# A change to a kernel

A Trainium2 kernel in raw Bass. Each change is traced through the code before it is run; then its result is given, and at the end why.

## The reference

~~~python
import numpy as np
import jax
import jax.numpy as jnp
def _softmax(x, axis=-1):
    return jax.nn.softmax(x, axis=axis)
def _gelu(x):
    return jax.nn.gelu(x, approximate=True)
def _silu(x):
    return jax.nn.silu(x)
def _sigmoid(x):
    return jax.nn.sigmoid(x)
def _layernorm(x, axis=-1, eps=1e-05):
    m = jnp.mean(x, axis=axis, keepdims=True)
    v = jnp.var(x, axis=axis, keepdims=True)
    return (x - m) / jnp.sqrt(v + eps)
def _scatter_add(tgt, idx, src, axis=0):
    return tgt.at[idx].add(src)
def _segment_sum(src, seg, n):
    return jax.ops.segment_sum(src, seg, n)
kernel_name = 'mk_adj_resnorm_d1_adj_r2_49085e'
def setup_inputs(seed: int=0):
    np.random.seed(seed)
    _w = jnp.asarray
    def _rec_inputs():
        import jax
        import jax.numpy as jnp
        _gk = jax.random.key(seed)
        x = -0.0006008 + 1.001 * jax.random.normal(jax.random.fold_in(_gk, 1), (8192, 128), jnp.float32)
        _a = jax.random.bernoulli(jax.random.fold_in(_gk, 2), 0.000976562, (8192, 8192))
        _a = jnp.logical_or(_a, jnp.eye(8192, dtype=bool))
        _af = _a.astype(jnp.float32)
        _af = _af * jax.random.uniform(jax.random.fold_in(_gk, 3), (8192, 8192), jnp.float32, 0.05, 1)
        adj = _af
        return (x, adj)
    x, adj = _rec_inputs()
    def _L0_gnn_setup():
        import jax, jax.numpy as jnp
        import numpy as np
        N = 5000
        F = 128
        key = jax.random.key(seed)
        k1, k2 = jax.random.split(key)
        x = jax.random.normal(k1, (N, F), dtype=jnp.float32)
        A = jax.random.uniform(k2, (N, N), dtype=jnp.float32)
        W = jnp.ones((F,), dtype=jnp.float32)
        return {'input': x, 'A': A, 'W': W}
    _L0_gnn_all = _L0_gnn_setup()
    _L0_gnn_in = {k: v for k, v in _L0_gnn_all.items() if k in ('W',)}
    del _L0_gnn_all
    return {'x': x, 'adj': adj, 'L0_gnn_W': _L0_gnn_in['W']}
def reference(x, adj, L0_gnn_W):
    import jax
    import jax.numpy as jnp
    def _L0_gnn_ref(input, A, W):
        import jax, jax.numpy as jnp
        import numpy as np
        N = 5000
        F = 128
        hidden = input * W
        return A @ hidden
    x = _layernorm(x + _L0_gnn_ref(x, adj, L0_gnn_W), axis=-1)
    return x
_drawn_inputs = setup_inputs
def setup_inputs(seed=0):
    import zlib
    import numpy as np
    out = dict(_drawn_inputs(seed))
    spreads = {'L0_gnn_W': (1.0, 0.2)}
    factors = {}
    for name, (base, spread) in spreads.items():
        noise = np.random.default_rng([zlib.crc32(name.encode()), seed]).standard_normal(out[name].shape)
        drawn = base * np.exp(spread * noise) if base else spread * noise
        out[name] = jnp.asarray(drawn.astype(out[name].dtype))
    for name, factor in factors.items():
        out[name] = (out[name] * factor).astype(out[name].dtype)
    return out
~~~

## The kernel

This version passes the check below.

~~~python
from contextlib import ExitStack
import concourse.bass as bass
from concourse import mybir
F32 = mybir.dt.float32
F32R = mybir.dt.float32r
ALU = mybir.AluOpType
ACT = mybir.ActivationFunctionType
P = 128
ROWS = 512
CHUNKS = 4
EPS = 1e-5
LINE = 2048
RAW = 8
HI = 3
LO = 3
XRING = 4
RESID = 2
BANKS = 7
FIRST = 6
FINE = 4
HALVED = 20
APART = 10
WARM = (7, 3)
LAST = 3
WEIGH_AFTER = 3
TURN_AFTER = 4
STATS_AFTER = 7
ROOT_AFTER = 9
NORM_AFTER = 10
STORE_AFTER = 18
def tile_at(t, tpg):
    if t < FIRST * tpg:
        return t % FIRST, t // FIRST
    return t // tpg, t % tpg
def resnorm_program(nc, x, head, adj, w, ident, xT, out):
    _, TPG, F = x.shape
    F //= CHUNKS
    TILES = FINE + adj.shape[0]
    GROUPS = TILES // TPG
    BLOCKS = ROWS // P
    assert F == P and GROUPS == TPG and CHUNKS * F == ROWS
    assert FINE <= min(FIRST, RAW) and (FINE + HALVED) % RAW == 0 and FIRST < BANKS
    def last_tile(g):
        return FIRST * (TPG - 1) + g if g < FIRST else (g + 1) * TPG - 1
    def epilogue_from(g):
        if g == 0:
            return last_tile(FIRST - 1)
        return max(last_tile(g), epilogue_from(g - 1) + APART)
    def epilogue_of(t, after):
        return [g for g in range(GROUPS - 1) if epilogue_from(g) + after == t]
    def parts(n):
        return [slice(i * CHUNKS // n, (i + 1) * CHUNKS // n) for i in range(n)]
    def pieces(t):
        return parts(CHUNKS if t < FINE else 2 if t < FINE + HALVED else 1)
    def high_pieces(t):
        return parts(CHUNKS if t < FINE + HALVED else 1)
    def made(t, i=None):
        done = sum(len(pieces(u)) for u in range(min(t, FINE + HALVED))) + max(t - FINE - HALVED, 0)
        return done + (len(pieces(t)) if i is None else i + 1)
    def high_made(t, chunks):
        done = sum(len(high_pieces(u)) for u in range(min(t, FINE + HALVED))) + max(t - FINE - HALVED, 0)
        return done + (chunks.stop if t < FINE + HALVED else 1)
    WHOLE = [(g, 0, BLOCKS) for g in range(GROUPS - 1)]
    HALVES = [(GROUPS - 1, 0, BLOCKS // 2), (GROUPS - 1, BLOCKS // 2, BLOCKS)]
    def unit(g, b0):
        return g + (1 if b0 else 0)
    def last_bank(h):
        return (GROUPS + h) % BANKS
    with ExitStack() as ctx:
        def sb(name, shape, dt=F32, align=LINE):
            return ctx.enter_context(nc.sbuf_tensor(name, shape, dt, align_bytes=align))
        def sem(name):
            return ctx.enter_context(nc.semaphore(name))
        x_sb = sb("x_sb", [P, XRING, CHUNKS * F])
        x_hi = sb("x_hi", [P, TPG, CHUNKS * F], F32R)
        x_lo = sb("x_lo", [P, TPG, CHUNKS * F], F32R)
        raw = sb("raw", [P, RAW, CHUNKS, ROWS])
        a_hi = sb("a_hi", [P, HI, CHUNKS, ROWS], F32R)
        a_lo = sb("a_lo", [P, LO, CHUNKS, ROWS], F32R)
        yT = sb("yT", [P, ROWS])
        x_res = sb("x_res", [P, RESID, ROWS])
        o_sb = sb("o_sb", [P, BLOCKS, F])
        ident_sb = sb("ident_sb", [P, P])
        w_sb = sb("w_sb", [P, 1], align=32)
        stats = sb("stats", [P, BLOCKS, 6], align=32)
        moments = sb("moments", [P, BLOCKS, 2], align=32)
        neg_half = sb("neg_half", [P, BLOCKS], align=32)
        root = sb("root", [P, BLOCKS], align=32)
        rstd0 = sb("rstd0", [P, BLOCKS], align=32)
        newton = sb("newton", [P, BLOCKS], align=32)
        rstd = sb("rstd", [P, BLOCKS], align=32)
        eps = sb("eps", [P, 1], align=32)
        sums = ctx.enter_context(nc.psum_tensor("sums", [P, BANKS, ROWS], F32))
        turned = ctx.enter_context(nc.psum_tensor("turned", [P, BLOCKS * F], F32))
        def half_turned(h):
            return turned if h == 0 else sums[:, last_bank(2)]
        consts_loaded = sem("consts_loaded")
        x_loaded = [sem(f"x_loaded{i}") for i in range(XRING)]
        res_loaded = [sem(f"res_loaded{i}") for i in range(RESID)]
        first_loaded = [[sem(f"first_loaded{t}_{c}") for c in range(CHUNKS)] for t in range(FINE)]
        half_loaded = [[sem(f"half_loaded{s}_{h}") for h in range(2)] for s in range(RAW)]
        tile_loaded = [sem(f"tile_loaded{s}") for s in range(RAW)]
        first_x_loaded = sem("first_x_loaded")
        zeros_made = sem("zeros_made")
        x_hi_made = sem("x_hi_made")
        x_lo_made = sem("x_lo_made")
        hi_made = sem("hi_made")
        lo_made = sem("lo_made")
        tile_used = sem("tile_used")
        weighed = sem("weighed")
        sums_turned = sem("sums_turned")
        eps_made = sem("eps_made")
        half_summed = sem("half_summed")
        half_joined = sem("half_joined")
        stats_made = sem("stats_made")
        moments_made = sem("moments_made")
        neg_half_made = sem("neg_half_made")
        root_made = sem("root_made")
        rstd0_made = sem("rstd0_made")
        newton_made = sem("newton_made")
        rstd_made = sem("rstd_made")
        rows_made = sem("rows_made")
        rows_stored = sem("rows_stored")
        CONSTS = 2 * 16
        def piece_landed(t, i):
            if t < FINE:
                return first_loaded[t][i], 16
            if t < FINE + HALVED:
                return half_loaded[t % RAW][i], 16 * (t // RAW + (0 if t % RAW < FINE else 1))
            return tile_loaded[t % RAW], 16 * ((t - FINE - HALVED) // RAW + 1)
        def hi_of(t, chunks):
            if t < TILES - 2:
                return a_hi[:, t % HI, chunks]
            return (x_lo if t == TILES - 1 else x_hi)[:, 0:CHUNKS][:, chunks]
        def lo_of(t, chunks):
            if t < TILES - 1:
                return a_lo[:, t % LO, chunks]
            return x_lo[:, CHUNKS:2 * CHUNKS][:, chunks]
        block = ctx.enter_context(nc.Block())
        @block.sync
        def _(sp):
            def load_x(k):
                if k >= XRING:
                    sp.wait_ge(x_lo_made, k - XRING + 1)
                fs = slice(F if k == 0 else 0, CHUNKS * F)
                sp.dma_start(x_sb[:, k % XRING, fs], x[:, k, fs]).then_inc(x_loaded[k % XRING], 16)
            def load(t):
                if t >= RAW:
                    sp.wait_ge(lo_made, made(t - RAW))
                for i, cs in enumerate(pieces(t)):
                    landed, _ = piece_landed(t, i)
                    if t >= FINE:
                        sp.dma_start(raw[:, t % RAW, cs], adj[t - FINE, :, cs]).then_inc(landed, 16)
                    elif (t, i) != (0, 0):
                        sp.dma_start(raw[:, t, i], head[t, i]).then_inc(landed, 16)
            def load_residual(g):
                if g >= RESID:
                    sp.wait_ge(weighed, g - RESID + 1)
                sp.dma_start(x_res[:, g % RESID], xT[g]).then_inc(res_loaded[g % RESID], 16)
            def store(g, b0, b1):
                sp.wait_ge(rows_made, g * BLOCKS + b1)
                sp.dma_start(out[g, :, b0:b1], o_sb[:, b0:b1]).then_inc(rows_stored, 16)
            sp.dma_start(x_sb[:, 0, 0:F], x[:, 0, 0:F]).then_inc(first_x_loaded, 16)
            for t in range(TILES):
                g, k = tile_at(t, TPG)
                if g == 0:
                    load_x(k)
                load(t)
                if t == 8 * FIRST:
                    sp.dma_start(w_sb[:, :], w).then_inc(consts_loaded, 16)
                    sp.dma_start(ident_sb[:, :], ident).then_inc(consts_loaded, 16)
                for soon in epilogue_of(t, 0):
                    load_residual(soon)
                if t == TILES - 2 * LAST:
                    load_residual(GROUPS - 1)
                for done in epilogue_of(t, STORE_AFTER):
                    store(*WHOLE[done])
            for done in range(GROUPS - 1):
                if epilogue_from(done) + STORE_AFTER >= TILES:
                    store(*WHOLE[done])
            store(*HALVES[0])
            store(GROUPS - 1, BLOCKS // 2, BLOCKS - 1)
            sp.wait_ge(rows_stored, 16 * (GROUPS + 2))
        @block.scalar
        def _(act):
            def split_x(k):
                fs = slice(F if k == 0 else 0, CHUNKS * F)
                act.wait_ge(x_loaded[k % XRING], 16 * (k // XRING + 1))
                act.activation(x_hi[:, k, fs], x_sb[:, k % XRING, fs], ACT.Copy).then_inc(x_hi_made, 1)
            def split_tile(t):
                if t >= TILES - 2:
                    act.wait_ge(tile_used, (GROUPS - 1) * TPG + 2 * CHUNKS)
                elif t >= HI:
                    act.wait_ge(tile_used, t - HI + 1)
                for i, cs in enumerate(high_pieces(t)):
                    landed, count = piece_landed(t, i * len(pieces(t)) // len(high_pieces(t)))
                    act.wait_ge(landed, count)
                    act.activation(hi_of(t, cs), raw[:, t % RAW, cs], ACT.Copy).then_inc(hi_made, 1)
                    if (t, i) == (0, 0):
                        split_x(0)
            def take_root(g, b0, b1):
                act.wait_ge(moments_made, g * BLOCKS + b1)
                if g and b0 == 0:
                    act.wait_ge(rstd_made, g)
                act.activation(root[:, b0:b1], moments[:, b0:b1, 1], ACT.Sqrt, bias=eps[:, 0:1])\
                   .then_inc(root_made, 1)
            def store(g, b0, b1):
                act.wait_ge(rows_made, g * BLOCKS + b1)
                act.dma_start(out[g, :, b0:b1], o_sb[:, b0:b1]).then_inc(rows_stored, 16)
            act.dma_start(raw[:, 0, 0], head[0, 0]).then_inc(first_loaded[0][0], 16)
            act.activation(root[0:1, 0:1], nc.const_aps.tensor(1.0, (1, 1), F32), ACT.Sqrt)
            act.wait_ge(eps_made, 1)
            act.wait_ge(first_x_loaded, 16)
            act.activation(x_hi[:, 0, 0:F], x_sb[:, 0, 0:F], ACT.Copy).then_inc(x_hi_made, 1)
            for t in range(TILES):
                g, k = tile_at(t, TPG)
                if g == 0 and k > 0:
                    split_x(k)
                split_tile(t)
                for done in epilogue_of(t, ROOT_AFTER):
                    take_root(*WHOLE[done])
            for half in HALVES:
                take_root(*half)
            store(GROUPS - 1, BLOCKS - 1, BLOCKS)
        @block.gpsimd
        def _(pool):
            for k in range(TPG):
                pool.wait_ge(x_hi_made, k + 2)
                if k == TPG - 1:
                    pool.wait_ge(tile_used, 1)
                pool.tensor_tensor(x_lo[:, k], x_sb[:, k % XRING], x_hi[:, k].bitcast(F32), ALU.subtract).then_inc(x_lo_made, 1)
        @block.vector
        def _(vec):
            def split_tile(t):
                if LO <= t < TILES - 1:
                    vec.wait_ge(tile_used, t - LO + 1)
                for i, cs in enumerate(pieces(t)):
                    vec.wait_ge(hi_made, high_made(t, cs))
                    vec.tensor_tensor(lo_of(t, cs), raw[:, t % RAW, cs],
                                      hi_of(t, cs).bitcast(F32), ALU.subtract).then_inc(lo_made, 1)
            def weigh(g):
                vec.wait_ge(tile_used, last_tile(g) + 1 if g < GROUPS - 1 else TILES - LAST)
                vec.wait_ge(res_loaded[g % RESID], 16 * (g // RESID + 1))
                if g:
                    vec.wait_ge(sums_turned, g)
                else:
                    vec.wait_ge(consts_loaded, CONSTS)
                vec.scalar_tensor_tensor(out=yT[:, :], in0=sums[:, g % BANKS], scalar=w_sb[:, 0:1],
                                         in1=x_res[:, g % RESID], op0=ALU.mult, op1=ALU.add)\
                   .then_inc(weighed, 1)
            def join(g, b0, b1):
                h = unit(0, b0)
                vec.wait_ge(half_summed, h + 1)
                vec.wait_ge(weighed, GROUPS)
                vec.scalar_tensor_tensor(out=yT[:, b0 * P:b1 * P], in0=sums[:, last_bank(h), b0 * P:b1 * P],
                                         scalar=w_sb[:, 0:1], in1=yT[:, b0 * P:b1 * P],
                                         op0=ALU.mult, op1=ALU.add).then_inc(half_joined, 1)
            def z_of(g, b):
                return (turned if g < GROUPS - 1 else half_turned(b // (BLOCKS // 2)))[:, b * F:(b + 1) * F]
            def statistics(g, b0, b1):
                for b in range(b0, b1):
                    vec.bn_stats(stats[:, b], z_of(g, b)).then_inc(stats_made, 1)
            def variance(g, b0, b1):
                for b in range(b0, b1):
                    vec.wait_ge(stats_made, g * BLOCKS + b + 1)
                    vec.bn_aggr(moments[:, b], stats[:, b]).then_inc(moments_made, 1)
                vec.wait_ge(moments_made, g * BLOCKS + b1)
                vec.tensor_scalar(neg_half[:, b0:b1], moments[:, b0:b1, 1], -0.5, -0.5 * EPS,
                                  ALU.mult, ALU.add).then_inc(neg_half_made, 1)
            def refine(g, b0, b1):
                u = unit(g, b0)
                vec.wait_ge(root_made, u + 1)
                vec.reciprocal(rstd0[:, b0:b1], root[:, b0:b1]).then_inc(rstd0_made, 1)
                vec.wait_ge(rstd0_made, u + 1)
                vec.wait_ge(neg_half_made, u + 1)
                vec.tensor_tensor(newton[:, b0:b1], neg_half[:, b0:b1], rstd0[:, b0:b1], ALU.mult)\
                   .then_inc(newton_made, 1)
                vec.wait_ge(newton_made, 2 * u + 1)
                vec.tensor_tensor(newton[:, b0:b1], newton[:, b0:b1], rstd0[:, b0:b1], ALU.mult)\
                   .then_inc(newton_made, 1)
                vec.wait_ge(newton_made, 2 * u + 2)
                vec.scalar_tensor_tensor(out=rstd[:, b0:b1], in0=newton[:, b0:b1], scalar=1.5,
                                         in1=rstd0[:, b0:b1], op0=ALU.add, op1=ALU.mult)\
                   .then_inc(rstd_made, 1)
            def rows(g, b0, b1):
                vec.wait_ge(rstd_made, unit(g, b0) + 1)
                if g:
                    vec.wait_ge(rows_stored, 16 * g)
                for b in range(b0, b1):
                    vec.tensor_scalar(o_sb[:, b], z_of(g, b), moments[:, b, 0:1], rstd[:, b:b + 1],
                                      ALU.subtract, ALU.mult).then_inc(rows_made, 1)
            vec.memset(x_lo[:, TPG - 1].bitcast(F32), 0.0).then_inc(zeros_made, 1)
            vec.memset(eps[:, :], EPS).then_inc(eps_made, 1)
            for t in range(TILES):
                split_tile(t)
                for done in epilogue_of(t, WEIGH_AFTER):
                    weigh(done)
                for done in epilogue_of(t, STATS_AFTER):
                    vec.wait_ge(sums_turned, done + 1)
                    statistics(done, 0, BLOCKS // 2)
                for done in epilogue_of(t, STATS_AFTER + 1):
                    statistics(done, BLOCKS // 2, BLOCKS)
                    variance(*WHOLE[done])
                for done in epilogue_of(t, NORM_AFTER):
                    refine(*WHOLE[done])
                for done in epilogue_of(t, NORM_AFTER + 1):
                    rows(*WHOLE[done])
            first, second = HALVES
            weigh(GROUPS - 1)
            join(*first)
            vec.wait_ge(sums_turned, unit(*first[:2]) + 1)
            statistics(*first)
            variance(*first)
            refine(*first)
            rows(*first)
            join(*second)
            vec.wait_ge(sums_turned, unit(*second[:2]) + 1)
            statistics(*second)
            variance(*second)
            refine(*second)
            rows(*second)
        @block.tensor
        def _(pe):
            def zeros(n):
                for _ in range(n):
                    pe.matmul(sums[:, BANKS - 1], x_lo[:, TPG - 1, 0:P], x_lo[:, TPG - 1], start=True, stop=True)
            def products(t):
                g, k = tile_at(t, TPG)
                bank = g % BANKS
                final = last_tile(g) if g < GROUPS - 1 else TILES - LAST - 1
                if g == 0 and k > 0:
                    pe.wait_ge(x_hi_made, k + 2)
                if k == 0 and g >= BANKS:
                    pe.wait_ge(weighed, g - BANKS + 1)
                def high(chunks):
                    for c in range(chunks.start, chunks.stop):
                        pe.matmul(sums[:, bank], x_hi[:, k, c * F:(c + 1) * F], hi_of(t, c),
                                  start=(k == 0 and c == 0), stop=False)
                def low(chunks):
                    for c in range(chunks.start, chunks.stop):
                        mm = pe.matmul(sums[:, bank], x_hi[:, k, c * F:(c + 1) * F], lo_of(t, c),
                                       start=False, stop=(t == final and c == CHUNKS - 1))
                    return mm
                def rest_of_x():
                    if g == 0:
                        pe.wait_ge(x_lo_made, k + 1)
                    for c in range(CHUNKS):
                        mm = pe.matmul(sums[:, bank], x_lo[:, k, c * F:(c + 1) * F], hi_of(t, c),
                                       start=False, stop=False)
                    return mm
                if t < FINE:
                    for i, cs in enumerate(pieces(t)):
                        if t == 0 and i < len(WARM):
                            zeros(WARM[i])
                        if t == 0 and i < 2:
                            pe.wait_ge(x_hi_made, i + 1)
                        pe.wait_ge(hi_made, high_made(t, cs))
                        high(cs)
                        pe.wait_ge(lo_made, made(t, i))
                        low(cs)
                    mm = rest_of_x()
                else:
                    for cs in high_pieces(t):
                        pe.wait_ge(hi_made, high_made(t, cs))
                        high(cs)
                    rest_of_x()
                    for i, cs in enumerate(pieces(t)):
                        pe.wait_ge(lo_made, made(t, i))
                        mm = low(cs)
                mm.then_inc(tile_used, 1)
            def last_products(t, b0, b1, between=None):
                _, k = tile_at(t, TPG)
                rows = slice(b0 * P, b1 * P)
                bank = last_bank(unit(0, b0))
                pe.wait_ge(hi_made, high_made(t, slice(0, CHUNKS)))
                for c in range(CHUNKS):
                    pe.matmul(sums[:, bank, rows], x_hi[:, k, c * F:(c + 1) * F], hi_of(t, c)[:, rows],
                              start=(t == TILES - LAST and c == 0), stop=False)
                for c in range(CHUNKS):
                    pe.matmul(sums[:, bank, rows], x_lo[:, k, c * F:(c + 1) * F], hi_of(t, c)[:, rows],
                              start=False, stop=False)
                if between:
                    turn(*between)
                pe.wait_ge(lo_made, made(t))
                for c in range(CHUNKS):
                    mm = pe.matmul(sums[:, bank, rows], x_hi[:, k, c * F:(c + 1) * F], lo_of(t, c)[:, rows],
                                   start=False, stop=(t == TILES - 1 and c == CHUNKS - 1))
                return mm
            def turn(g, b0, b1):
                if g < GROUPS - 1:
                    pe.wait_ge(weighed, g + 1)
                else:
                    pe.wait_ge(half_joined, unit(0, b0) + 1)
                if g == 0:
                    pe.wait_ge(consts_loaded, CONSTS)
                elif b0 == 0:
                    pe.wait_ge(rows_made, g * BLOCKS)
                to = turned if g < GROUPS - 1 else half_turned(unit(0, b0))
                for b in range(b0, b1):
                    mm = pe.transpose(to[:, b * F:(b + 1) * F], yT[:, b * P:(b + 1) * P], ident_sb[:, :])
                mm.then_inc(sums_turned, 1)
            pe.wait_ge(zeros_made, 1)
            for t in range(TILES - LAST):
                products(t)
                for done in epilogue_of(t, TURN_AFTER):
                    turn(*WHOLE[done])
            first, second = HALVES
            for t in range(TILES - LAST, TILES):
                mm = last_products(t, *first[1:])
            mm.then_inc(half_summed, 1)
            for t in range(TILES - LAST, TILES):
                mm = last_products(t, *second[1:], between=first if t == TILES - LAST else None)
            mm.then_inc(half_summed, 1)
            turn(*second)
def kernel(x, adj, L0_gnn_W):
    import numpy as np
    import concourse.bacc as bacc
    from concourse.bass_utils import run_bass_kernel_spmd
    n, f = x.shape
    groups, chunks = n // ROWS, n // P
    tiles = chunks // CHUNKS
    adj_t = np.asarray(adj).reshape(groups, ROWS, tiles, CHUNKS, P).transpose(0, 2, 4, 3, 1)
    order = [tile_at(t, tiles) for t in range(groups * tiles)]
    arrays = {
        "x_l": np.ascontiguousarray(np.asarray(x).reshape(chunks, P, f).transpose(1, 0, 2))
               .reshape(P, tiles, CHUNKS * f),
        "head_l": np.stack([adj_t[g, k].transpose(1, 0, 2) for g, k in order[:FINE]]),
        "adj_l": np.stack([adj_t[g, k] for g, k in order[FINE:]]),
        "w_l": np.asarray(L0_gnn_W).reshape(f, 1),
        "ident_l": np.eye(P, dtype=np.float32),
        "xT_l": np.ascontiguousarray(np.asarray(x).reshape(groups, ROWS, f).transpose(0, 2, 1)),
    }
    nc = bacc.Bacc("TRN2", target_bir_lowering=False, num_devices=1)
    aps = [nc.dram_tensor(name, a.shape, F32, kind="ExternalInput").ap() for name, a in arrays.items()]
    out = nc.dram_tensor("out_l", [groups, P, ROWS // P, f], F32, kind="ExternalOutput").ap()
    resnorm_program(nc, *aps, out)
    r = run_bass_kernel_spmd(nc, [arrays], core_ids=[0])
    return r.results[0]["out_l"].transpose(0, 2, 1, 3).reshape(n, f)
~~~

## The check

Each version is built for the chip and then run in the instruction-level simulator with its race detector on. The run must end, and the outputs must be finite and agree with the reference within bounds. A version can fail by a data race, a semaphore race, a deadlock, NaN or inf, wrong values, a read of memory that it has not written, or a refusal by the build. The simulator fills memory that was never written with NaN and refuses most reads of bytes that still belong to an earlier tile.

## Change 1, to the kernel above

~~~diff
--- before.py
+++ after.py
@@ -18,7 +18,8 @@
 BANKS = 7
 FIRST = 6
 FINE = 4
-HALVED = 20
+HALVED = 28
+LAG = 3
 APART = 10
 WARM = (7, 3)
 LAST = 3
@@ -40,6 +41,8 @@
     BLOCKS = ROWS // P
     assert F == P and GROUPS == TPG and CHUNKS * F == ROWS
     assert FINE <= min(FIRST, RAW) and (FINE + HALVED) % RAW == 0 and FIRST < BANKS
+    PACED = FINE + HALVED
+    assert LAG < CHUNKS
     def last_tile(g):
         return FIRST * (TPG - 1) + g if g < FIRST else (g + 1) * TPG - 1
     def epilogue_from(g):
@@ -51,15 +54,15 @@
     def parts(n):
         return [slice(i * CHUNKS // n, (i + 1) * CHUNKS // n) for i in range(n)]
     def pieces(t):
-        return parts(CHUNKS if t < FINE else 2 if t < FINE + HALVED else 1)
+        return parts(CHUNKS if t < FINE else 2 if t < PACED else 1)
     def high_pieces(t):
-        return parts(CHUNKS if t < FINE + HALVED else 1)
+        return parts(CHUNKS if t < PACED else 1)
     def made(t, i=None):
-        done = sum(len(pieces(u)) for u in range(min(t, FINE + HALVED))) + max(t - FINE - HALVED, 0)
+        done = sum(len(pieces(u)) for u in range(min(t, PACED))) + max(t - FINE - HALVED, 0)
         return done + (len(pieces(t)) if i is None else i + 1)
     def high_made(t, chunks):
-        done = sum(len(high_pieces(u)) for u in range(min(t, FINE + HALVED))) + max(t - FINE - HALVED, 0)
-        return done + (chunks.stop if t < FINE + HALVED else 1)
+        done = sum(len(high_pieces(u)) for u in range(min(t, PACED))) + max(t - FINE - HALVED, 0)
+        return done + (chunks.stop if t < PACED else 1)
     WHOLE = [(g, 0, BLOCKS) for g in range(GROUPS - 1)]
     HALVES = [(GROUPS - 1, 0, BLOCKS // 2), (GROUPS - 1, BLOCKS // 2, BLOCKS)]
     def unit(g, b0):
@@ -89,11 +92,15 @@
         rstd0 = sb("rstd0", [P, BLOCKS], align=32)
         newton = sb("newton", [P, BLOCKS], align=32)
         rstd = sb("rstd", [P, BLOCKS], align=32)
+        neg_mean = sb("neg_mean", [P, 1], align=32)
+        centred = sb("centred", [P, F])
         eps = sb("eps", [P, 1], align=32)
         sums = ctx.enter_context(nc.psum_tensor("sums", [P, BANKS, ROWS], F32))
         turned = ctx.enter_context(nc.psum_tensor("turned", [P, BLOCKS * F], F32))
-        def half_turned(h):
-            return turned if h == 0 else sums[:, last_bank(2)]
+        def last_turned(b):
+            return turned if b < BLOCKS // 2 else sums[:, last_bank(b)]
+        def z_of(g, b):
+            return (turned if g < GROUPS - 1 else last_turned(b))[:, b * F:(b + 1) * F]
         consts_loaded = sem("consts_loaded")
         x_loaded = [sem(f"x_loaded{i}") for i in range(XRING)]
         res_loaded = [sem(f"res_loaded{i}") for i in range(RESID)]
@@ -109,6 +116,11 @@
         tile_used = sem("tile_used")
         weighed = sem("weighed")
         sums_turned = sem("sums_turned")
+        early_turned = sem("early_turned")
+        hi_used = sem("hi_used")
+        neg_mean_made = sem("neg_mean_made")
+        centred_made = sem("centred_made")
+        last_row_made = sem("last_row_made")
         eps_made = sem("eps_made")
         half_summed = sem("half_summed")
         half_joined = sem("half_joined")
@@ -125,7 +137,7 @@
         def piece_landed(t, i):
             if t < FINE:
                 return first_loaded[t][i], 16
-            if t < FINE + HALVED:
+            if t < PACED:
                 return half_loaded[t % RAW][i], 16 * (t // RAW + (0 if t % RAW < FINE else 1))
             return tile_loaded[t % RAW], 16 * ((t - FINE - HALVED) // RAW + 1)
         def hi_of(t, chunks):
@@ -163,8 +175,10 @@
             sp.dma_start(x_sb[:, 0, 0:F], x[:, 0, 0:F]).then_inc(first_x_loaded, 16)
             for t in range(TILES):
                 g, k = tile_at(t, TPG)
-                if g == 0:
-                    load_x(k)
+                if t == 0:
+                    load_x(0)
+                elif (t + 2) % FIRST == 0 and t + 2 < FIRST * TPG:
+                    load_x((t + 2) // FIRST)
                 load(t)
                 if t == 8 * FIRST:
                     sp.dma_start(w_sb[:, :], w).then_inc(consts_loaded, 16)
@@ -183,6 +197,7 @@
             sp.wait_ge(rows_stored, 16 * (GROUPS + 2))
         @block.scalar
         def _(act):
+            LAST_BLOCK = BLOCKS - 1
             def split_x(k):
                 fs = slice(F if k == 0 else 0, CHUNKS * F)
                 act.wait_ge(x_loaded[k % XRING], 16 * (k // XRING + 1))
@@ -191,7 +206,7 @@
                 if t >= TILES - 2:
                     act.wait_ge(tile_used, (GROUPS - 1) * TPG + 2 * CHUNKS)
                 elif t >= HI:
-                    act.wait_ge(tile_used, t - HI + 1)
+                    act.wait_ge(hi_used, t - HI + 1)
                 for i, cs in enumerate(high_pieces(t)):
                     landed, count = piece_landed(t, i * len(pieces(t)) // len(high_pieces(t)))
                     act.wait_ge(landed, count)
@@ -204,9 +219,16 @@
                     act.wait_ge(rstd_made, g)
                 act.activation(root[:, b0:b1], moments[:, b0:b1, 1], ACT.Sqrt, bias=eps[:, 0:1])\
                    .then_inc(root_made, 1)
-            def store(g, b0, b1):
-                act.wait_ge(rows_made, g * BLOCKS + b1)
-                act.dma_start(out[g, :, b0:b1], o_sb[:, b0:b1]).then_inc(rows_stored, 16)
+            def last_row():
+                g, b = GROUPS - 1, LAST_BLOCK
+                act.wait_ge(neg_mean_made, 1)
+                act.activation(centred[:, :], z_of(g, b), ACT.Identity, bias=neg_mean[:, 0:1]).then_inc(centred_made, 1)
+                act.wait_ge(centred_made, 1)
+                act.wait_ge(rstd_made, GROUPS + 1)
+                act.wait_ge(rows_stored, 16 * g)
+                act.activation(o_sb[:, b], centred[:, :], ACT.Copy, scale=rstd[:, b:b + 1]).then_inc(last_row_made, 1)
+                act.wait_ge(last_row_made, 1)
+                act.dma_start(out[g, :, b:b + 1], o_sb[:, b:b + 1]).then_inc(rows_stored, 16)
             act.dma_start(raw[:, 0, 0], head[0, 0]).then_inc(first_loaded[0][0], 16)
             act.activation(root[0:1, 0:1], nc.const_aps.tensor(1.0, (1, 1), F32), ACT.Sqrt)
             act.wait_ge(eps_made, 1)
@@ -214,14 +236,14 @@
             act.activation(x_hi[:, 0, 0:F], x_sb[:, 0, 0:F], ACT.Copy).then_inc(x_hi_made, 1)
             for t in range(TILES):
                 g, k = tile_at(t, TPG)
-                if g == 0 and k > 0:
-                    split_x(k)
                 split_tile(t)
+                if (t + 2) % FIRST == 0 and t + 2 < FIRST * TPG:
+                    split_x((t + 2) // FIRST)
                 for done in epilogue_of(t, ROOT_AFTER):
                     take_root(*WHOLE[done])
             for half in HALVES:
                 take_root(*half)
-            store(GROUPS - 1, BLOCKS - 1, BLOCKS)
+            last_row()
         @block.gpsimd
         def _(pool):
             for k in range(TPG):
@@ -255,8 +277,6 @@
                 vec.scalar_tensor_tensor(out=yT[:, b0 * P:b1 * P], in0=sums[:, last_bank(h), b0 * P:b1 * P],
                                          scalar=w_sb[:, 0:1], in1=yT[:, b0 * P:b1 * P],
                                          op0=ALU.mult, op1=ALU.add).then_inc(half_joined, 1)
-            def z_of(g, b):
-                return (turned if g < GROUPS - 1 else half_turned(b // (BLOCKS // 2)))[:, b * F:(b + 1) * F]
             def statistics(g, b0, b1):
                 for b in range(b0, b1):
                     vec.bn_stats(stats[:, b], z_of(g, b)).then_inc(stats_made, 1)
@@ -267,6 +287,9 @@
                 vec.wait_ge(moments_made, g * BLOCKS + b1)
                 vec.tensor_scalar(neg_half[:, b0:b1], moments[:, b0:b1, 1], -0.5, -0.5 * EPS,
                                   ALU.mult, ALU.add).then_inc(neg_half_made, 1)
+            def mean_of_last():
+                vec.tensor_scalar(neg_mean[:, :], moments[:, BLOCKS - 1, 0:1], -1.0, None, ALU.mult)\
+                   .then_inc(neg_mean_made, 1)
             def refine(g, b0, b1):
                 u = unit(g, b0)
                 vec.wait_ge(root_made, u + 1)
@@ -314,59 +337,76 @@
             refine(*first)
             rows(*first)
             join(*second)
+            vec.wait_ge(early_turned, 1)
+            statistics(GROUPS - 1, BLOCKS // 2, BLOCKS - 1)
             vec.wait_ge(sums_turned, unit(*second[:2]) + 1)
-            statistics(*second)
+            statistics(GROUPS - 1, BLOCKS - 1, BLOCKS)
             variance(*second)
+            mean_of_last()
             refine(*second)
-            rows(*second)
+            rows(GROUPS - 1, BLOCKS // 2, BLOCKS - 1)
         @block.tensor
         def _(pe):
             def zeros(n):
                 for _ in range(n):
                     pe.matmul(sums[:, BANKS - 1], x_lo[:, TPG - 1, 0:P], x_lo[:, TPG - 1], start=True, stop=True)
+            def high_chunk(t, c):
+                g, k = tile_at(t, TPG)
+                if t % FIRST == 0 and c < 2:
+                    pe.wait_ge(x_hi_made, c + 1 if t == 0 else k + 2)
+                pe.wait_ge(hi_made, high_made(t, slice(c, c + 1)))
+                pe.matmul(sums[:, g % BANKS], x_hi[:, k, c * F:(c + 1) * F], hi_of(t, c),
+                          start=(k == 0 and c == 0), stop=False)
+            def rest_chunk(t, c):
+                g, k = tile_at(t, TPG)
+                if g == 0 and c == 0:
+                    pe.wait_ge(x_lo_made, k + 1)
+                mm = pe.matmul(sums[:, g % BANKS], x_lo[:, k, c * F:(c + 1) * F], hi_of(t, c),
+                               start=False, stop=False)
+                if c == CHUNKS - 1:
+                    mm.then_inc(hi_used, 1)
+            def low_chunk(t, c):
+                g, k = tile_at(t, TPG)
+                pe.wait_ge(lo_made, made(t, c * len(pieces(t)) // CHUNKS))
+                mm = pe.matmul(sums[:, g % BANKS], x_hi[:, k, c * F:(c + 1) * F], lo_of(t, c),
+                               start=False, stop=False)
+                if c == CHUNKS - 1:
+                    mm.then_inc(tile_used, 1)
+            def first_products():
+                zeros(WARM[0])
+                high_chunk(0, 0)
+                low_chunk(0, 0)
+                zeros(WARM[1])
+                high_chunk(0, 1)
+                rest_chunk(0, 0)
+                rest_chunk(0, 1)
+                for c in range(2, CHUNKS):
+                    high_chunk(0, c)
+                    rest_chunk(0, c)
+            def paced_products(t):
+                for c in range(CHUNKS):
+                    high_chunk(t, c)
+                    rest_chunk(t, c)
+                    behind = t * CHUNKS + c - LAG
+                    low_chunk(behind // CHUNKS, behind % CHUNKS)
             def products(t):
                 g, k = tile_at(t, TPG)
                 bank = g % BANKS
                 final = last_tile(g) if g < GROUPS - 1 else TILES - LAST - 1
-                if g == 0 and k > 0:
+                if g == 0:
                     pe.wait_ge(x_hi_made, k + 2)
                 if k == 0 and g >= BANKS:
                     pe.wait_ge(weighed, g - BANKS + 1)
-                def high(chunks):
-                    for c in range(chunks.start, chunks.stop):
-                        pe.matmul(sums[:, bank], x_hi[:, k, c * F:(c + 1) * F], hi_of(t, c),
-                                  start=(k == 0 and c == 0), stop=False)
-                def low(chunks):
-                    for c in range(chunks.start, chunks.stop):
-                        mm = pe.matmul(sums[:, bank], x_hi[:, k, c * F:(c + 1) * F], lo_of(t, c),
-                                       start=False, stop=(t == final and c == CHUNKS - 1))
-                    return mm
-                def rest_of_x():
-                    if g == 0:
-                        pe.wait_ge(x_lo_made, k + 1)
-                    for c in range(CHUNKS):
-                        mm = pe.matmul(sums[:, bank], x_lo[:, k, c * F:(c + 1) * F], hi_of(t, c),
-                                       start=False, stop=False)
-                    return mm
-                if t < FINE:
-                    for i, cs in enumerate(pieces(t)):
-                        if t == 0 and i < len(WARM):
-                            zeros(WARM[i])
-                        if t == 0 and i < 2:
-                            pe.wait_ge(x_hi_made, i + 1)
-                        pe.wait_ge(hi_made, high_made(t, cs))
-                        high(cs)
-                        pe.wait_ge(lo_made, made(t, i))
-                        low(cs)
-                    mm = rest_of_x()
-                else:
-                    for cs in high_pieces(t):
-                        pe.wait_ge(hi_made, high_made(t, cs))
-                        high(cs)
-                    rest_of_x()
-                    for i, cs in enumerate(pieces(t)):
-                        pe.wait_ge(lo_made, made(t, i))
-                        mm = low(cs)
+                pe.wait_ge(hi_made, high_made(t, slice(0, CHUNKS)))
+                for c in range(CHUNKS):
+                    pe.matmul(sums[:, bank], x_hi[:, k, c * F:(c + 1) * F], hi_of(t, c),
+                              start=(k == 0 and c == 0), stop=False)
+                for c in range(CHUNKS):
+                    rest_chunk(t, c)
+                pe.wait_ge(lo_made, made(t))
+                for c in range(CHUNKS):
+                    mm = pe.matmul(sums[:, bank], x_hi[:, k, c * F:(c + 1) * F], lo_of(t, c),
+                                   start=False, stop=(t == final and c == CHUNKS - 1))
                 mm.then_inc(tile_used, 1)
             def last_products(t, b0, b1, between=None):
                 _, k = tile_at(t, TPG)
@@ -395,12 +435,18 @@
                     pe.wait_ge(consts_loaded, CONSTS)
                 elif b0 == 0:
                     pe.wait_ge(rows_made, g * BLOCKS)
-                to = turned if g < GROUPS - 1 else half_turned(unit(0, b0))
                 for b in range(b0, b1):
-                    mm = pe.transpose(to[:, b * F:(b + 1) * F], yT[:, b * P:(b + 1) * P], ident_sb[:, :])
+                    mm = pe.transpose(z_of(g, b), yT[:, b * P:(b + 1) * P], ident_sb[:, :])
+                    if g == GROUPS - 1 and b0 and b < b1 - 1:
+                        mm.then_inc(early_turned, 1)
                 mm.then_inc(sums_turned, 1)
             pe.wait_ge(zeros_made, 1)
-            for t in range(TILES - LAST):
+            first_products()
+            for t in range(1, PACED):
+                paced_products(t)
+            for c in range(CHUNKS - LAG, CHUNKS):
+                low_chunk(PACED - 1, c)
+            for t in range(PACED, TILES - LAST):
                 products(t)
                 for done in epilogue_of(t, TURN_AFTER):
                     turn(*WHOLE[done])
~~~

### Trace

Constants: TPG = GROUPS = 16, TILES = 256, BLOCKS = 4, HI = LO = 3, RAW = 8, PACED = 32.

1. Hunks in order.
- `HALVED` goes from 20 to 28 and `LAG = 3` is new. `PACED` replaces a sum in `pieces`, `high_pieces`, `made`, `high_made` and `piece_landed`.
- New SBUF: `neg_mean` [P,1] and `centred` [P,F].
- `last_turned(b)` replaces `half_turned`, so block 3 goes to bank `last_bank(3)`. `z_of` becomes shared.
- New semaphores: `early_turned`, `hi_used`, `neg_mean_made`, `centred_made`, `last_row_made`.
- SP and ScalarE issue `load_x` and `split_x` two tiles earlier.
- The ScalarE `a_hi` slot guard changes from `tile_used` to `hi_used`.
- ScalarE forms and stores the last row block in `last_row`.
- VectorE splits the statistics of the second half, adds `mean_of_last`, and drops `rows` for block 3.
- PE gets `high_chunk`, `rest_chunk`, `low_chunk`, `first_products` and `paced_products`. `products` is rewritten and `turn` signals `early_turned`.

2. Halved counts. (4+28)%8 = 0 holds. `half_loaded[t % RAW]` is waited for at 16*(t//8 + 0 or 1). Tile 4 gives 16, tile 8 gives 16 and tile 12 gives 32. Tile 31 gives 64, the fourth use of slot 7 (7, 15, 23, 31). `tile_loaded` starts at tile 32 with 16. `made` still subtracts FINE+HALVED = 32. These agree.

3. Space. Large buffers are x_sb 8192, x_hi and x_lo 65536, raw 65536, a_hi and a_lo 49152, and yT, x_res and o_sb 8192, a sum of 196608. `ident_sb` adds 512, the small ones a few hundred, and `centred` 512 after alignment. That is about 199200 bytes of roughly 212992. It fits.

4. Earlier x loads. `(t + 2) % FIRST == 0` gives t=4 for k=1, t=10 for k=2, and t=88 for k=15; t=94 is excluded by `< FIRST * TPG`. At k=4 (t=22) SP waits `x_lo_made >= 1`, which needs `x_hi_made >= 2`, made during tile 0. PE tile 6 waits `x_hi_made >= 3`, which `split_x(1)` after `split_tile(4)` supplies. `split_tile(4)` needs `hi_used >= 2`, from tiles 0 and 1. No cycle appears.

5. PE order of low chunks. `first_products` does low (0,0). `paced_products(1)` does (0,1), (0,2), (0,3), (1,0). At t=31, c=3 the chunk behind is 124, which is (31,0); the tail does (31,1) to (31,3). Each is done once. In `high_chunk`, `start` is set at k=0, c=0 only, ahead of every other matmul of that bank; the open groups 0 to 5 sit in banks 0 to 5, and `zeros` writes bank 6. The accumulation flags hold. `tile_used` reaches 1 after both `zeros` runs, so Pool's guard for `x_lo[:, 15]` still covers them.

6. The `a_hi` guard. ScalarE now does `act.wait_ge(hi_used, t - HI + 1)` and then overwrites `a_hi[:, t % HI]`. `hi_used` is incremented by `rest_chunk(t, 3)`. The readers of slot t%3 holding tile t-3 are PE's high and rest matmuls, and VectorE's `vec.tensor_tensor(lo_of(t, cs), raw[...], hi_of(t, cs).bitcast(F32), ALU.subtract)`. Does `hi_used` cover the VectorE read? Under the removed guard, `tile_used` came from the last low matmul (rest_of_x for t < FINE, still after the low waits), behind `pe.wait_ge(lo_made, made(t, i))`, so it covered that read.

7. First trip, ScalarE t=3 writing slot 0. It waits `hi_used >= 1`. Before that increment PE runs `first_products`, whose only `lo_made` wait is in `low_chunk(0, 0)`: value made(0,0) = 1. The high and rest chunks 1 to 3 wait only on `hi_made`, `x_hi_made` and `x_lo_made`. So when `hi_used` becomes 1, only VectorE's piece 0 of tile 0 is known finished. ScalarE's write of `a_hi[:, 0, 1]` for tile 3 has no order with VectorE's read of `a_hi[:, 0, 1]` for tile 0.

8. Does another wait on ScalarE close it? `act.wait_ge(landed, count)` for tile 3 is `first_loaded[3][i]`, whose DMA has no `lo_made` wait because t < RAW. For later tiles SP waits `lo_made` for tile t-8, not t-3. `split_x(0)` waits `x_loaded[0]`; `split_x(k)` in general reaches Pool's `x_lo_made`, which never waits on VectorE's subtraction. Nothing on ScalarE's path reaches `lo_made` of tile 0 pieces 1 to 3.

9. Middle trips. In `paced_products(10)`, `rest_chunk(10, 3)` follows the low chunk for index 10*4+2-3 = 39, which is (9,3). So `hi_used` = 11 implies `lo_made` through tile 9 only. ScalarE tile 13 waits for 11 and overwrites slot 1, still open to VectorE's reads for tile 10. In `products(100)` every `rest_chunk` precedes `pe.wait_ge(lo_made, made(t))`, so `hi_used` = 101 implies only tile 99. ScalarE tile 103 overwrites slot 1 against VectorE's subtraction of tile 100. `take_root` waits on `moments_made`, but only once per epilogue. At t=253 the wait is for 251, with tile 250 open in the same manner. The engines have separate instruction streams ordered only by semaphores, as the Trainium skill's big-picture page says, so this is a real unordered write against a read.

10. `a_lo` side. VectorE waits `tile_used >= t-2`, signalled by the low chunk 3 of tile t-3. The slot's only reader is PE, so this one is closed.

11. Last tiles. Tiles 254 and 255 keep `tile_used >= 248`, covering k 0 to 7 of group 15 for the reused `x_hi` and `x_lo` slots. `hi_used` reaches 253, above the largest wait of 251.

12. Tail banks. Halves use banks 2 and 3; block 2 turns into bank 4 and block 3 into bank (16+3)%7 = 5. Statistics of block 2 read bank 4 while PE writes bank 5. Later ScalarE reads bank 5 after `neg_mean_made`, which follows VectorE's statistics of block 3, while VectorE's row of block 2 reads bank 4. `early_turned` counts once, at b=2. No bank conflict.

13. Tail values. `rstd_made` reaches 15+1+1 = 17 = GROUPS+1. `neg_mean` follows the wait on `moments_made` in `variance`. `centred` is written and then read behind `centred_made`, and the store behind `last_row_made`. Stores total 15+3 = 18, matching GROUPS+2. `rows_stored >= 240` on ScalarE is safe because `rstd_made` = 17 follows `rows(*first)`, which waited for 240.

14. Weighing. Counts, space, banks and the tail hold, and no cycle was found. One fault stands: the slot guard moved to `hi_used` lost its order with VectorE's read of `a_hi`. It is met first at ScalarE tile 3, chunk 1, and recurs through most of the run. Values may come out right if VectorE keeps up, but the missing order is there on every schedule. The forecast is a data race reported by the detector.

Verdict before the run: it fails with a data race (chance of passing: 5 in 100).

### Result

The version failed with a data race.

~~~text
RaceCondition: Single-core race (core 0)
WRITE(a_hi) without proper synchronization with prior op READ(a_hi) which is DVE instruction #4, but this WRITE is only synchronized with DVE instructions through #3.
Prior Instruction I-1786 : DVE TensorTensor wait:S[hi_made]>=2 out=[dt.float32r@a_lo_set+512:[[6144, 128], [1, 512]]] in=[dt.float32@raw_set+512:[[16384, 128], [1, 512]], dt.float32@a_hi_set+512:[[6144, 128], [1, 512]]] op=AluOpType.subtract  update:S[lo_made]++1
Current Instruction I-728 : ACT Activation wait:S[first_loaded3_1]>=16 out=[dt.float32r@a_hi_set+512:[[6144, 128], [1, 512]]] in=[dt.float32@raw_set+6656:[[16384, 128], [1, 512]], 0, 1, 0] func=ActivationFunctionType.Copy  update:S[hi_made]++1
~~~

## Trying a fix

Step 7 found it: DVE #4 reads chunk 1 of tile 0 from `a_hi_set+512`, which I-728 overwrites for tile 3. #3 is chunk 0, all that `hi_used` covers. ScalarE must also wait for `lo_made` through tile `t - HI`, on every trip.

~~~diff
--- before.py
+++ after.py
@@ -208,4 +208,5 @@
                 elif t >= HI:
                     act.wait_ge(hi_used, t - HI + 1)
+                    act.wait_ge(lo_made, made(t - HI))
                 for i, cs in enumerate(high_pieces(t)):
                     landed, count = piece_landed(t, i * len(pieces(t)) // len(high_pieces(t)))
~~~

The two waits cover both readers of the slot: `hi_used` the matmuls and `lo_made` every subtraction of tile `t - HI`. That subtraction needs only earlier ScalarE tiles and a `tile_used` count three tiles further back, so no cycle should form. Tiles 254 and 255 write elsewhere. No space or increment is added. The remaining risk is a second fault hidden in `last_row` or the bank changes, whose counts agree on recounting. Chance of passing: 88 in 100.

The patched version passed the check.

The run confirms in the simulator that the patch cures the race and that no deadlock follows; the version was not run on a chip. It gives up rewriting chunk 0 while later pieces of tile `t - HI` are still being subtracted. "ScalarE must also wait" is too strong: PE could carry the order before it raises `hi_used`. "needs only" omits the epilogue's waits, such as those in `weigh`, `refine` and `rows` and the one for `sums_turned` before `statistics`, which VectorE passes on the way.

## Why change 1 failed

The code and the detector give the rule: a slot may be rewritten only after its readers on every engine are ordered before the write. Before the change, `tile_used` followed PE's `lo_made` waits and so covered VectorE too. The Trainium skill's big-picture page says engines synchronize only through semaphores, so a chip could subtract a later tile's high part; that harm was not run.

The trace in hindsight. Step 7 decided it, with the very pair reported. Step 8 has one false phrase: Pool's `x_lo_made`, "which never waits on VectorE's subtraction". For k=15 Pool waits for `tile_used` 1, which `low_chunk(0, 3)` raises after `lo_made` 4. The conclusion stands, since tile 3 needs no `load_x` that waits for `x_lo_made`, and `x_lo_made` 1, which PE waits for before it raises `hi_used` to 1, needs only `x_hi_made` 2 and no subtraction by VectorE. Step 1 also says that `split_x` is issued two tiles earlier on ScalarE. It moves by one: it stood between `split_tile(6k - 1)` and `split_tile(6k)`, and now follows `split_tile(6k - 2)`. Only SP's `load_x` moves by two, and the fault does not depend on this. The failing run shows only the first occurrence; the recurrences in step 9 follow from the code. The pass of the patched version bears out, for the simulator, what steps 2 to 5 and 10 to 13 conclude about space, counts, tail banks and deadlock.

To carry over. When a slot guard is moved to an earlier semaphore, list every engine that reads the slot and check that the new increment, or another wait, comes after each one's read.
